# A change to a kernel

A Trainium2 kernel in raw Bass for eight cores. Each change is traced through the code before it is run; then its result is given, and at the end why.

## The inputs

From the reference program:

~~~python
kernel_name = 'mk_seq_preln_d1_jaxref_1024_1d2050'
def setup_inputs(seed: int = 0):
    np.random.seed(seed)
    _w = jnp.asarray
    def _L0_attn_setup():
        import jax, jax.numpy as jnp
        import numpy as np
        import math
        from functools import partial
        N_HEAD = 16
        CHUNK = 64
        key = jax.random.key(seed)
        ks = jax.random.split(key, 5)
        B, T, D = (4, 4096, 1024)
        s = 0.02
        return {'x': jax.random.normal(ks[0], (B, T, D), jnp.float32), 'Wq': jax.random.normal(ks[1], (D, D), jnp.float32) * s, 'Wk': jax.random.normal(ks[2], (D, D), jnp.float32) * s, 'Wv': jax.random.normal(ks[3], (D, D), jnp.float32) * s, 'Wo': jax.random.normal(ks[4], (D, D), jnp.float32) * s, 'alpha_raw': jnp.zeros((1, N_HEAD, 1, 1), jnp.float32), 'beta_raw': jnp.zeros((1, N_HEAD, 1, 1), jnp.float32)}
    _L0_attn_in = _L0_attn_setup()
    def _L0_ffn_setup():
        import jax, jax.numpy as jnp
        import numpy as np
        DM, NE, ES, ESZ = (1024, 16, 4, 64)
        BATCH, SEQ = (8, 2048)
        key = jax.random.key(seed)
        k = jax.random.split(key, 5)
        scale = 0.02
        return {'x': jax.random.normal(k[0], (BATCH, SEQ, DM), dtype=jnp.float32), 'controller': jax.random.normal(k[1], (DM, NE, ES), dtype=jnp.float32) * scale, 'f1': jax.random.normal(k[2], (DM, NE, ES, ESZ), dtype=jnp.float32) * scale, 'f2': jax.random.normal(k[3], (NE, ES, ESZ, DM), dtype=jnp.float32) * scale, 'bias': jax.random.normal(k[4], (NE, ES, ESZ), dtype=jnp.float32) * scale}
    _L0_ffn_in = _L0_ffn_setup()
    _d = {
        "L0_attn_x": _L0_attn_in["x"],
        "L0_attn_Wq": _L0_attn_in["Wq"],
        "L0_attn_Wk": _L0_attn_in["Wk"],
        "L0_attn_Wv": _L0_attn_in["Wv"],
        "L0_attn_Wo": _L0_attn_in["Wo"],
        "L0_attn_alpha_raw": _L0_attn_in["alpha_raw"],
        "L0_attn_beta_raw": _L0_attn_in["beta_raw"],
        "L0_ffn_controller": _L0_ffn_in["controller"],
        "L0_ffn_f1": _L0_ffn_in["f1"],
        "L0_ffn_f2": _L0_ffn_in["f2"],
        "L0_ffn_bias": _L0_ffn_in["bias"],
    }
    _x0 = _d["L0_attn_x"]
    _d["L0_attn_x"] = jax.random.normal(jax.random.fold_in(jax.random.key(seed), 1), (16, 2048, 1024), dtype=_x0.dtype)
    del _x0
    return _d
~~~

## The kernel

This version passes the check below. Parts that the changes do not touch are left out, as marked.

~~~python
import numpy as np
from contextlib import ExitStack
import concourse.bass as bass
import concourse.mybir as mybir
from concourse.bass_utils import run_bass_kernel_spmd
F32 = mybir.dt.float32
BF16 = mybir.dt.bfloat16
AF = mybir.ActivationFunctionType
ALU = mybir.AluOpType
AX = mybir.AxisListType.X
NCORE = 8
TC = 4096
D = 1024
NH = 16
NT = 32
NCONST = 16 * 14
PREP = 13
NY = 8
NR = 12
NPRE = 4
class Signal:
    def __init__(self, sem):
        self.sem = sem
        self.n = 0
    def on(self, ins, by=1):
        ins.then_inc(self.sem, by)
        self.n += by
        return self.n
def hrow(h):
    return (h % 2) * 8 + h // 2
def build_nc():
    nc = bass.Bass("TRN2", target_bir_lowering=False)
    ap = {}
    def din(name, shape):
        ap[name] = nc.dram_tensor(name, shape, F32, kind="ExternalInput").ap()
        return ap[name]
# ... lines 37 to 53 left out
    out_h = nc.dram_tensor("out", [TC, D], F32, kind="ExternalOutput").ap()
    x1_d = nc.dram_tensor("x1d", [TC, D], BF16, kind="Internal").ap()
    f1_d = nc.dram_tensor("f1d", [4096, D], BF16, kind="Internal").ap()
    f2_d = nc.dram_tensor("f2d", [4096, D], BF16, kind="Internal").ap()
    with ExitStack() as ctx:
        def sb(stack, name, shape, dt=BF16):
            return stack.enter_context(nc.sbuf_tensor(name, shape, dt))
        def ps(stack, name, shape, dt=F32):
            return stack.enter_context(nc.psum_tensor(name, shape, dt))
        def sem(name):
            return ctx.enter_context(nc.semaphore(name))
# ... lines 65 to 83 left out
def choice_load(y, env, n):
    y.dma_start(out=env["y_sb"][n % NY], in_=env["x1_d"][n * 128:n * 128 + 128, :]).then_inc(env["s_yx"][n % NY], 16)
def choice_stats(v, env, n):
    y, stat, bst = env["y_sb"][n % NY], env["s_ystat"], env["bst_y"]
    v.wait_ge(env["s_yx"][n % NY], 16 * (n // NY + 1))
    if n > 0:
        v.wait_ge(stat, 3 * n)
    if n > 1:
        v.wait_ge(env["s_yln"], 2 * n - 2)
    v.bn_stats(bst[:, 0:6], y[:, 0:512]).then_inc(stat, 1)
    v.bn_stats(bst[:, 6:12], y[:, 512:1024]).then_inc(stat, 1)
    v.wait_ge(stat, 3 * n + 2)
    v.bn_aggr(env["mv_y"][n % 2][:, 0:2], bst[:, 0:12]).then_inc(stat, 1)
def choice_ln(s, env, n):
    rstd, s_ln = env["rstd_y"][n % 2], env["s_yln"]
    s.wait_ge(env["s_ystat"], 3 * n + 3)
    if n > 1:
        s.wait_ge(env["s_y"], n - 1)
    s.activation(rstd[:, 0:1], env["mv_y"][n % 2][:, 1:2], AF.Ln, bias=env["cst"][:, 0:1]).then_inc(s_ln, 1)
    s.wait_ge(s_ln, 2 * n + 1)
    s.activation(rstd[:, 1:2], rstd[:, 0:1], AF.Exp, scale=-0.5).then_inc(s_ln, 1)
def choice_norm(v, env, n):
    y = env["y_sb"][n % NY]
    v.wait_ge(env["s_yln"], 2 * n + 2)
    v.tensor_scalar(y, y, env["mv_y"][n % 2][:, 0:1], env["rstd_y"][n % 2][:, 1:2],
                    ALU.subtract, ALU.mult).then_inc(env["s_y"], 1)
def phase_a(nc, ctx, sb, ps, sem, env):
    x_h, x1_d = env["x_h"], env["x1_d"]
# ... lines 112 to 136 left out
    s_q = sem("s_q")
    s_sq = sem("s_sq")
    s_kss = sem("s_kss")
    s_kmax = sem("s_kmax")
    s_rk = sem("s_rk")
    s_ktm = sem("s_ktm")
    s_tk = sem("s_tk")
    s_kfm = sem("s_kfm")
    s_ka = sem("s_ka")
    s_pg = sem("s_pg")
    s_g = sem("s_g")
    s_mask = sem("s_mask")
    s_pa = sem("s_pa")
    s_a = sem("s_a")
    s_ai = sem("s_ai")
    s_pb = sem("s_pb")
    s_b = sem("s_b")
    s_pw = sem("s_pw")
    s_w = sem("s_w")
    s_ph = sem("s_ph")
# ... lines 157 to 162 left out
    s_exp = sem("s_exp")
    s_ptm = sem("s_ptm")
    s_pden = sem("s_pden")
    s_lden = sem("s_lden")
# ... lines 167 to 170 left out
    s_o = sem("s_o")
    s_pwo = sem("s_pwo")
    s_x1 = sem("s_x1")
    with ExitStack() as pa:
# ... lines 175 to 178 left out
        mlo = sb(pa, "mlo", [128, 64])
        mup = sb(pa, "mup", [128, 64])
# ... lines 181 to 191 left out
        xn_fm = [sb(pa, f"xnf{b}", [128, 1024]) for b in range(2)]
        kaq_fm = [sb(pa, f"kaq{b}", [128, 2048]) for b in range(3)]
        kraw = sb(pa, "kraw", [128, 1024], F32)
        sq_sb = sb(pa, "sq_sb", [128, 1024], F32)
        kss = sb(pa, "kss", [128, 16], F32)
        rk = sb(pa, "rk", [128, 16], F32)
        k_tm = [sb(pa, f"kt{b}", [128, 1024]) for b in range(3)]
        k_fm = [sb(pa, f"kf{b}", [128, 1024]) for b in range(3)]
        v_tm = [sb(pa, f"vt{b}", [128, 1024]) for b in range(3)]
        g_sb = sb(pa, "g_sb", [128, 1024])
        A = [sb(pa, f"A{k}", [128, 1024]) for k in range(5)]
        AI5 = sb(pa, "AI5", [128, 1024])
        B = [sb(pa, f"B{k}", [128, 1024]) for k in range(5)]
        W = [sb(pa, f"W{k}", [128, 1024]) for k in range(2)]
        Wf = sb(pa, "Wf", [128, 1024])
        RHS = sb(pa, "RHS", [128, 1024])
        H_sb = sb(pa, "H_sb", [128, 1024])
        M_sb = sb(pa, "M_sb", [128, 1024])
        Ms_sb = sb(pa, "Ms_sb", [128, 1024])
        PT = [sb(pa, f"PT{b}", [128, 1024]) for b in range(2)]
        rden = sb(pa, "rden", [128, 1024], F32)
        Pn = sb(pa, "Pn", [128, 1024])
        o_fm = sb(pa, "o_fm", [128, 1024])
        x1_sb = [sb(pa, f"x1b{b}", [128, 1024]) for b in range(2)]
        psD0 = ps(pa, "psD0", [128, 512])
        psD1 = ps(pa, "psD1", [128, 512])
        psXY = ps(pa, "psXY", [128, 2048])
        psWW = ps(pa, "psW", [128, 1024])
        psX, psY, psW = psXY[:, 0:1024], psXY[:, 1024:2048], psWW[:, :]
        psT = psD0[:, :].bitcast(BF16)
        gram_scores = psXY[:, :].rearrange("p (h b c) -> p h b c", b=2, c=64)
        ka_fm = [kaq[:, 0:1024] for kaq in kaq_fm]
        q_fm = [kaq[:, 1024:2048] for kaq in kaq_fm]
        def heads(ap):
            return ap.rearrange("p (h c) -> p h c", c=64)
        def by_mask(m):
            return m[:, :].unsqueeze(1).broadcast_to([128, 16, 64])
        def home(h, s, k):
            return s if h % 2 == 0 or k % 2 == 0 else 1 - s
        def xbuf(t):
            return x_sb[(t + 3) % 7]
        def sync(y):
            def load_x(t, part):
                row = part // 2 * 2048 + t * 64 + part % 2 * 32
                y.dma_start(out=xbuf(t)[part * 32:part * 32 + 32, :], in_=x_h[row:row + 32, :]).then_inc(s_x[t % 7], 16)
            def store_x1(t, hf):
                y.wait_ge(s_x1, 2 * t + hf + 1)
                y.dma_start(out=x1_d[t * 128:t * 128 + 128, hf * 512:hf * 512 + 512],
                            in_=x1_sb[t % 2][:, hf * 512:hf * 512 + 512]).then_inc(s_x1st[t % 2], 16)
# ... lines 241 to 245 left out
            for i in range(0, NT + 3):
                if i + 3 < NT:
                    y.wait_ge(s_v, 2 * i + 1)
                    if i > 3:
                        y.wait_ge(s_x1, 2 * (i - 3))
                    load_x(i + 3, 0)
                    y.wait_ge(s_v, 2 * i + 2)
                    load_x(i + 3, 1)
                    y.wait_ge(s_q, 2 * i + 1)
                    load_x(i + 3, 2)
                    y.wait_ge(s_q, 2 * i + 2)
                    load_x(i + 3, 3)
                if i == NT:
                    y.wait_ge(s_x1, 2 * 28)
                    y.wait_ge(s_x1st[0], 32 * 3)
                    y.wait_ge(s_x1st[1], 32 * 3)
# ... lines 262 to 268 left out
        def pool(g):
# ... lines 270 to 289 left out
            def cast(u, part):
                if not 0 <= u < NT:
                    return
                w_h, w_d = (f1_h, f1_d) if part < 4 else (f2_h, f2_d)
                r, c = u * 128 + part % 4 // 2 * 64, part % 2 * 512
                g.dma_start(out=w_d[r:r + 64, c:c + 512], in_=w_h[r:r + 64, c:c + 512]).then_inc(s_cast, 16)
            for i in range(0, NT + 3):
                u, e, j = i - 2, i - 3, i - 1
                if 0 <= u < NT:
                    g.wait_ge(s_exp, u + 1)
                    g.tensor_tensor(heads(PT[u % 2][:, :]), heads(PT[u % 2][:, :]), by_mask(mj), ALU.mult).then_inc(s_ptm, 1)
                cast(u, 0)
                if 0 <= j < NT:
                    g.wait_ge(s_kfm, j + 1)
                    g.tensor_tensor(ka_fm[j % 3].rearrange("p (a t) -> p a t", a=8),
                                    k_fm[j % 3][:, :].rearrange("p (a t) -> p a t", a=8),
                                    nega[:, :].unsqueeze(2).broadcast_to([128, 8, 128]), ALU.mult).then_inc(s_ka, 1)
                if i < NT:
                    g.wait_ge(s_kraw, 2 * i + 2)
                    g.tensor_tensor(sq_sb[:], kraw[:], kraw[:], ALU.mult).then_inc(s_sq, 1)
                cast(u, 1)
                cast(u, 2)
                if 0 <= e < NT - 1:
                    g.wait_ge(s_m, e + 1)
                    g.tensor_tensor(Ms_sb[:, :].rearrange("p (s a c) -> p s a c", s=2, a=8),
                                    M_sb[:, :].rearrange("p (s a c) -> p s a c", s=2, a=8),
                                    b01[:, :].unsqueeze(1).unsqueeze(3).broadcast_to([128, 2, 8, 64]),
                                    ALU.mult).then_inc(s_ms, 1)
                cast(u, 3)
                if i < NT:
                    g.wait_ge(s_rk, 2 * i + 2)
                    g.tensor_tensor(heads(k_tm[i % 3][:, :]), heads(kraw[:, :]),
                                    rk[:, :].unsqueeze(2).broadcast_to([128, 16, 64]), ALU.mult).then_inc(s_ktm, 1)
                cast(u, 4)
                if 0 <= u < NT:
                    g.wait_ge(s_rec, u + 1)
                    if u > 0:
                        g.wait_ge(s_po, u)
                    g.tensor_tensor(Pn[:], PT[u % 2][:], rden[:], ALU.mult).then_inc(s_pn, 1)
                cast(u, 5)
                if 0 <= j < NT - 1:
                    g.wait_ge(s_g, j + 1)
                    g.tensor_tensor(heads(A[0][:, :]), heads(g_sb[:, :]), by_mask(mlo), ALU.mult).then_inc(s_mask, 1)
                cast(u, 6)
                if 0 <= j < NT - 1:
                    g.tensor_tensor(heads(B[0][:, :]), heads(g_sb[:, :]), by_mask(mup), ALU.mult).then_inc(s_mask, 1)
                cast(u, 7)
            g.wait_ge(s_cast, 16 * 8 * NT)
        def act(s):
            def ln_first(t):
                s.wait_ge(s_stat, 3 * t + 3)
                s.activation(rstd[:, 0:1], mv[:, 1:2], AF.Ln, bias=cst[:, 0:1]).then_inc(s_ln, 1)
            def ln_second(t):
                s.wait_ge(s_ln, 2 * t + 1)
                s.activation(rstd[:, 1:2], rstd[:, 0:1], AF.Exp, scale=-0.5).then_inc(s_ln, 1)
            def power_a(u, k, src):
                s.wait_ge(s_pa, 5 * u + k)
                s.copy(A[k][:], src).then_inc(s_a, 1)
            def power_b(u, k):
                s.wait_ge(s_pb, 4 * u + k)
                s.copy(B[k][:], psX).then_inc(s_b, 1)
            def k_half(i, hf):
                s.wait_ge(s_pk, 2 * i + hf + 1)
                s.copy(kraw[:, hf * 512:hf * 512 + 512], (psD0, psD1)[hf][:, :]).then_inc(s_kraw, 1)
            def v_half(i, hf):
                s.wait_ge(s_pv, 2 * i + hf + 1)
                s.copy(v_tm[i % 3][:, hf * 512:hf * 512 + 512], (psD0, psD1)[hf][:, :]).then_inc(s_v, 1)
            def q_half(i, hf):
                s.wait_ge(s_pq, 2 * i + hf + 1)
                s.copy(q_fm[i % 3][:, hf * 512:hf * 512 + 512], (psD0, psD1)[hf][:, :]).then_inc(s_q, 1)
            def o_copy(e):
                s.wait_ge(s_po, e + 1)
                s.copy(o_fm[:, :].rearrange("p (a s c) -> p s a c", a=8, s=2),
                       psY.rearrange("p (s a c) -> p s a c", s=2, a=8)).then_inc(s_o, 1)
            s.wait_ge(s_prep, 2)
            ln_first(0)
            ln_second(0)
            for i in range(-1, NT + 3):
# ... lines 368 to 392 left out
                if proj:
                    s.wait_ge(s_rk, 2 * i + 1)
                    s.activation(rk[:], rk[:], AF.Exp, scale=-0.5).then_inc(s_rk, 1)
                if i + 2 < NT:
                    ln_first(i + 2)
# ... lines 398 to 401 left out
                if attend:
                    s.wait_ge(s_pden, u + 1)
                    if u > 0:
                        s.wait_ge(s_pn, u)
                    s.activation(rden[:], psY, AF.Ln).then_inc(s_lden, 1)
                if i + 2 < NT:
                    ln_second(i + 2)
                if attend:
                    s.wait_ge(s_lden, u + 1)
                    s.activation(rden[:], rden[:], AF.Exp, scale=-1.0).then_inc(s_rec, 1)
                if i == -1:
                    s.wait_ge(s_const, NCONST)
                    s.activation(ab_sb[:, :], ab_sb[:, :], AF.Exp, scale=-1.0).then_inc(s_esig, 1)
                if 0 <= j < NT:
                    s.wait_ge(s_pg, j + 1)
                    if j < NT - 1:
                        s.copy(heads(g_sb[:, :]), gram_scores[:, :, 0, :]).then_inc(s_g, 1)
                    s.activation(heads(PT[j % 2][:, :]), gram_scores[:, :, 1, :], AF.Exp, scale=0.125).then_inc(s_exp, 1)
                if proj:
                    q_half(i, 1)
                if solve:
                    power_a(u, 4, psY)
                    power_b(u, 4)
                if i >= NT + 1:
                    choice_ln(s, env, 2 * (i - NT - 1))
                    choice_ln(s, env, 2 * (i - NT - 1) + 1)
        def pe(t):
            def k_part(i, hf, lo, hi):
                if lo == 0 and hf == 0:
                    t.wait_ge(s_xfm, i + 1)
                    if i > 3:
                        t.wait_ge(s_x1, 2 * (i - 4) + 1)
                    elif i > 0:
                        t.wait_ge(s_kfm, i)
                if lo == 0 and hf == 1:
                    if i > 3:
                        t.wait_ge(s_x1, 2 * (i - 4) + 2)
                    elif i > 0:
                        t.wait_ge(s_q, 2 * i)
                for kc in range(lo, hi):
                    ins = t.matmul((psD0, psD1)[hf][:, :], xn_fm[i % 2][:, kc * 128:(kc + 1) * 128],
                                   wk_sb[:, kc * 1024 + hf * 512:kc * 1024 + hf * 512 + 512],
                                   start=(kc == 0), stop=(kc == 7))
                if hi == 8:
                    ins.then_inc(s_pk, 1)
            def v_part(i, hf, lo, hi):
                if lo == 0:
                    t.wait_ge(s_kraw, 2 * i + hf + 1)
                for kc in range(lo, hi):
                    ins = t.matmul((psD0, psD1)[hf][:, :], xn_fm[i % 2][:, kc * 128:(kc + 1) * 128],
                                   wv_sb[:, kc * 1024 + hf * 512:kc * 1024 + hf * 512 + 512],
                                   start=(kc == 0), stop=(kc == 7))
                if hi == 8:
                    ins.then_inc(s_pv, 1)
            def x_turn(i):
                t.wait_ge(s_xn, i + 1)
                if i > 0:
                    t.wait_ge(s_v, 2 * i - 1)
                for kc in range(8):
                    ins = t.transpose(psT[:, kc * 128:(kc + 1) * 128], xn_tm[:, kc * 128:(kc + 1) * 128], ident_bf[:])
                ins.then_inc(s_tx, 1)
            def q_part(i, hf, lo, hi):
                if lo == 0:
                    if hf == 1:
                        t.wait_ge(s_v, 2 * i + 2)
                    elif i + 1 < NT:
                        t.wait_ge(s_xfm, i + 2)
                    else:
                        t.wait_ge(s_v, 2 * i + 1)
                for oc in range(lo, hi):
                    col = hf * 512 + oc * 128
                    for kc in range(8):
                        ins = t.matmul((psD0, psD1)[hf][:, oc * 128:oc * 128 + 128],
                                       wq_sb[:, kc * 1024 + col:kc * 1024 + col + 128],
                                       xn_fm[i % 2][:, kc * 128:(kc + 1) * 128],
                                       start=(kc == 0), stop=(kc == 7))
                if hi == 4:
                    ins.then_inc(s_pq, 1)
            def k_turn(i):
                t.wait_ge(s_ktm, i + 1)
                t.wait_ge(s_q, 2 * i + 1)
                for oc in range(8):
                    ins = t.transpose(psT[:, oc * 128:(oc + 1) * 128], k_tm[i % 3][:, oc * 128:(oc + 1) * 128],
                                      ident_bf[:])
                ins.then_inc(s_tk, 1)
            def wo_half(e, hf):
                t.wait_ge(s_o, e + 1)
                if hf == 0:
                    t.wait_ge(s_kfm, min(e + 4, NT))
                    if e + 3 >= NT:
                        t.wait_ge(s_x1, 2 * (e - 1) + 1)
                else:
                    t.wait_ge(s_q, 2 * min(e + 4, NT))
                    if e + 3 >= NT:
                        t.wait_ge(s_x1, 2 * (e - 1) + 2)
                for oc in range(8):
                    ins = t.matmul((psD0, psD1)[hf][:, :], o_fm[:, oc * 128:(oc + 1) * 128],
                                   wo_sb[:, oc * 1024 + hf * 512:oc * 1024 + hf * 512 + 512],
                                   start=(oc == 0), stop=(oc == 7))
                ins.then_inc(s_pwo, 1)
            def gram_and_scores(j):
                t.wait_ge(s_ka, j + 1)
                t.wait_ge(s_q, 2 * j + 2)
                if j > 0:
                    t.wait_ge(s_b, 4 * (j - 1) + 3)
                    t.wait_ge(s_lden, j)
                for h in range(NH):
                    r, hr = (h % 2) * 64, hrow(h)
                    for s in range(2):
                        c = (h // 2) * 128 + s * 64
                        ins = t.matmul(psXY[s * 64:s * 64 + 64, hr * 128:hr * 128 + 128], k_fm[j % 3][r:r + 64, c:c + 64],
                                       kaq_fm[j % 3][:, :].rearrange("p (b x) -> p b x", b=2)[r:r + 64, :, c:c + 64],
                                       start=True, stop=True, tile_position=(r, s * 64))
                ins.then_inc(s_pg, 1)
            def power(u, k, left, right, dst, width, s_done):
                for h in range(NH):
                    hr = hrow(h)
                    for s in range(2):
                        r, c = home(h, s, k) * 64, home(h, s, k + 1) * 64
                        ins = t.matmul(dst[c:c + 64, hr * 64:hr * 64 + width],
                                       left[k][r:r + 64, hr * 64:hr * 64 + 64],
                                       right[k][r:r + 64, hr * 64:hr * 64 + width],
                                       start=True, stop=True, tile_position=(r, c))
                ins.then_inc(s_done, 1)
            def power_a(u, k):
                if k == 1:
                    t.wait_ge(s_mask, 2 * u + 2)
                    if u > 0:
                        t.wait_ge(s_o, u)
                    power(u, 0, B, A, psY, 64, s_pa)
                elif k == 2 or k == 3:
                    t.wait_ge(s_b, 4 * u + k - 1)
                    power(u, k - 1, B, A, psX, 64, s_pa)
                elif k == 4:
                    if u + 2 < NT:
                        t.wait_ge(s_g, u + 2)
                    t.wait_ge(s_exp, u + 2)
                    power(u, 3, B, A, psY, 64, s_pa)
                else:
                    t.wait_ge(s_b, 4 * u + 4)
                    power(u, 4, B, A, psX, 32, s_pa)
            def power_b(u, k):
                if k == 1:
                    if u > 0:
                        t.wait_ge(s_ai, u)
                elif k < 4:
                    t.wait_ge(s_a, 4 * u + k)
                power(u, k - 1, A, B, psX, 64, s_pb)
            def factor(u, k):
                if k > 0:
                    t.wait_ge(s_w, 6 * u + k)
                elif u > 0:
                    t.wait_ge(s_m, u)
                def w_old(r, h):
                    if k == 0:
                        return k_tm[u % 3][r:r + 64, h * 64:h * 64 + 64]
                    return W[(k + 1) % 2][r:r + 64, hrow(h) * 64:hrow(h) * 64 + 64]
                if k < 5:
                    for par in range(2):
                        for half in range(2):
                            r, c = half * 64, (half if par == 0 else 1 - half) * 64
                            if k == 0:
                                old = k_tm[u % 3][:, :].rearrange("p (a b c) -> p b a c", a=8, b=2)[r:r + 64, par, :, :]
                            else:
                                old = W[(k + 1) % 2][r:r + 64, par * 512:par * 512 + 512]
                            t.matmul(psW[c:c + 64, par * 512:par * 512 + 512], ident_bf[r:r + 64, r:r + 64], old,
                                     start=True, stop=False, tile_position=(r, c), skip_group_check=True)
                if k == 0:
                    t.wait_ge(s_mask, 2 * u + 1)
                elif k < 5:
                    t.wait_ge(s_a, 4 * u + k)
                else:
                    t.wait_ge(s_ai, u + 1)
                left = A[k] if k < 5 else AI5
                for h in range(NH):
                    hr = hrow(h)
                    for s in range(2):
                        r, c = home(h, s, k) * 64, home(h, s, k + 1) * 64
                        ins = t.matmul(psW[c:c + 64, hr * 64:hr * 64 + 64], left[r:r + 64, hr * 64:hr * 64 + 64],
                                       w_old(r, h), start=(k == 5), stop=True, tile_position=(r, c),
                                       skip_group_check=True)
                ins.then_inc(s_pw, 1)
            def state_m(e):
                t.wait_ge(s_w, 6 * e + 6)
                t.wait_ge(s_rhs, e + 1)
                for h in range(NH):
                    p, hr = (h % 2) * 64, hrow(h)
                    for s in range(2):
                        c = s * 512 + (h // 2) * 64
                        ins = t.matmul(psW[p:p + 64, c:c + 64], RHS[s * 64:s * 64 + 64, hr * 64:hr * 64 + 64],
                                       Wf[s * 64:s * 64 + 64, hr * 64:hr * 64 + 64],
                                       start=True, stop=True, tile_position=(s * 64, p))
                ins.then_inc(s_pm, 1)
            def state_h(e):
                t.wait_ge(s_a, 4 * (e + 1) + 1)
                for h in range(NH):
                    p, hr = (h % 2) * 64, hrow(h)
                    for s in range(2):
                        c = s * 512 + (h // 2) * 64
                        ins = t.matmul(psY[p:p + 64, c:c + 64], Wf[s * 64:s * 64 + 64, hr * 64:hr * 64 + 64],
                                       RHS[s * 64:s * 64 + 64, hr * 64:hr * 64 + 64],
                                       start=True, stop=True, tile_position=(s * 64, p))
                ins.then_inc(s_ph, 1)
            def k_by_h(u):
                t.wait_ge(s_ka, u + 1)
                if u > 0:
                    t.wait_ge(s_h, u)
# ... lines 609 to 619 left out
            def row_sums(u):
                t.wait_ge(s_ptm, u + 1)
                if u < NT - 1:
                    t.wait_ge(s_rhs, u + 1)
                else:
                    t.wait_ge(s_o, u)
                for hf in range(2):
                    ins = t.matmul(psY[:, hf * 512:hf * 512 + 512], onesblk[:], PT[u % 2][:, hf * 512:hf * 512 + 512],
                                   start=True, stop=True)
                ins.then_inc(s_pden, 1)
            def o_value(u, s, h):
                p, hr = (h % 2) * 64, hrow(h)
                c = s * 512 + (h // 2) * 64
                return t.matmul(psY[p:p + 64, c:c + 64], v_tm[u % 3][s * 64:s * 64 + 64, h * 64:h * 64 + 64],
                                Pn[s * 64:s * 64 + 64, hr * 64:hr * 64 + 64],
                                start=False, stop=True, tile_position=(s * 64, p), skip_group_check=True)
            def queries(e):
                if e < NT - 1:
                    t.wait_ge(s_a, 4 * e + 4)
                else:
                    t.wait_ge(s_lden, e + 1)
                if e > 0:
                    t.wait_ge(s_ms, e)
# ... lines 643 to 651 left out
            def values(e):
                t.wait_ge(s_pn, e + 1)
                t.wait_ge(s_pqm, e + 1)
                for h in range(NH):
                    o_value(e, 0, h)
                    ins = o_value(e, 1, h)
                ins.then_inc(s_po, 1)
            t.wait_ge(s_ident, 16)
            for i in range(-1, NT + 3):
# ... lines 661 to 715 left out
                    power_b(u, 3)
                    factor(u, 1)
                if attend:
                    row_sums(u)
                if proj:
                    q_part(i, 1, 0, 2)
                    k_turn(i)
                if solve:
                    factor(u, 2)
                if 0 <= i - 1 < NT:
                    gram_and_scores(i - 1)
                if proj:
                    q_part(i, 1, 2, 4)
                if i == 3:
                    t.wait_ge(s_wo, 16)
                if ends:
                    wo_half(e, 0)
                if solve:
                    power_a(u, 4)
                    factor(u, 3)
                    power_b(u, 4)
                if ends:
                    wo_half(e, 1)
        def dve(v):
            def stats(t):
                xt = xbuf(t)
                v.wait_ge(s_x[t % 7], 64 * (t // 7 + 1))
                if t > 0:
                    v.wait_ge(s_ln, 2 * t)
                v.bn_stats(bst[:, 0:6], xt[:, 0:512]).then_inc(s_stat, 1)
                v.bn_stats(bst[:, 6:12], xt[:, 512:1024]).then_inc(s_stat, 1)
            def gather_stats(t):
                v.wait_ge(s_stat, 3 * t + 2)
                v.bn_aggr(mv[:, 0:2], bst[:, 0:12]).then_inc(s_stat, 1)
            def normal(t):
                v.wait_ge(s_ln, 2 * t + 2)
                if t > 0:
                    v.wait_ge(s_tx, t)
                v.tensor_scalar(xn_tm[:], xbuf(t)[:], mv[:, 0:1], rstd[:, 1:2],
                                ALU.subtract, ALU.mult).then_inc(s_xn, 1)
            def factor(u, k):
                v.wait_ge(s_pw, 6 * u + k + 1)
                v.tensor_copy((Wf if k == 5 else W[k % 2])[:], psW[:, 0:1024]).then_inc(s_w, 1)
            def x1_half(e, hf):
                if hf == 0:
                    if e > 1:
                        v.wait_ge(s_x1st[e % 2], 32 * (e // 2))
                v.wait_ge(s_pwo, 2 * e + hf + 1)
                v.tensor_add(x1_sb[e % 2][:, hf * 512:hf * 512 + 512], xbuf(e)[:, hf * 512:hf * 512 + 512],
                             (psD0, psD1)[hf][:, :]).then_inc(s_x1, 1)
            prep = Signal(s_prep)
            prep.on(v.memset(ones3[:], 1.0))
# ... lines 768 to 770 left out
            normal(0)
            prep.on(v.memset(onesblk[:], 0.0))
            prep.on(v.memset(H_sb[:], 0.0))
            prep.on(v.memset(M_sb[:], 0.0))
            zero = prep.on(v.memset(Ms_sb[:], 0.0))
            v.wait_ge(s_prep, zero)
            prep.on(v.memset(onesblk[0:64, 0:64], 1.0))
            prep.on(v.memset(onesblk[64:128, 64:128], 1.0))
            for i in range(-1, NT + 3):
                u, e = i - 2, i - 3
                proj = 0 <= i < NT
                solve = 0 <= u < NT - 1
                ends = 0 <= e < NT
                state = 0 <= e < NT - 1
                if state:
                    v.wait_ge(s_pa, 5 * e + 5)
                    v.tensor_tensor(heads(AI5[:, :])[:, :, 0:32], heads(psX)[:, :, 0:32],
                                    eye2[:, 0:32].unsqueeze(1).broadcast_to([128, 16, 32]), ALU.add).then_inc(s_ai, 1)
                    factor(e, 4)
# ... lines 790 to 798 left out
                if 0 <= e < NT - 2:
                    v.wait_ge(s_ph, e + 1)
                    v.tensor_add(H_sb[:], H_sb[:], psY).then_inc(s_h, 1)
                if proj:
                    v.wait_ge(s_sq, i + 1)
                    v.reduce_sum(kss[:, :].unsqueeze(2), heads(sq_sb[:, :]), axis=AX).then_inc(s_kss, 1)
                if i + 1 < NT:
                    v.wait_ge(s_tx, i + 2)
# ... lines 807 to 814 left out
                if solve:
                    v.wait_ge(s_pkh, u + 1)
                    v.tensor_add(RHS[:, :].rearrange("p (b a c) -> p b a c", b=2, a=8),
                                 v_tm[u % 3][:, :].rearrange("p (a b c) -> p b a c", a=8, b=2),
                                 psY.rearrange("p (b a c) -> p b a c", b=2, a=8)).then_inc(s_rhs, 1)
                    factor(u, 1)
                if proj:
                    v.wait_ge(s_tk, i + 1)
                    v.tensor_copy(k_fm[i % 3][:], psT).then_inc(s_kfm, 1)
                if solve:
                    factor(u, 2)
                if i == NT + 2:
                    choice_norm(v, env, 0)
                    choice_norm(v, env, 1)
                    choice_stats(v, env, 2)
                if ends:
                    x1_half(e, 0)
                if i == NT + 1:
                    choice_stats(v, env, 0)
                if i == NT + 2:
                    choice_stats(v, env, 3)
# ... lines 836 to 863 left out
def phase_b(nc, ctx, sb, ps, sem, env):
# ... lines 865 to 879 left out
    s_pg = sem("b_pg")
# ... lines 881 to 895 left out
    with ExitStack() as pb:
        R = sb(pb, "R", [128, 65536])
# ... lines 898 to 905 left out
        P = [ps(pb, f"P{b}", [128, 1024]) for b in range(4)]
# ... lines 907 to 919 left out
        def place(e):
            return R_expert[:, :, e // 32, :, e % 32, :]
        def half_tiles(ap):
            return ap.rearrange("p (c t g) -> p c t g", c=4, t=32)
        def gather_place(n, q):
            return R_tile[:, 4 * q:4 * q + 4, n % 16, :, :].rearrange("p cb h r -> p h cb r")
        def gathered_ps(q):
            return P[q % 2][:, 0:1024].rearrange("p (h cb r) -> p h cb r", h=2, cb=4)
        def slot(p):
            r = p % NR
            if r >= 10:
                return env["xy_sb"][r - 8][:, :].bitcast(BF16)
            at = (0, 1, 4, 5, 6, 7, 8, 9, 2, 3)[r] * 2048
            return ring[:, at:at + 2048]
        def w1(p):
            return slot(p)[:, 0:1024]
        def w2(p):
            return slot(p)[:, 1024:2048]
        def landed(m):
            p = m % 32
            return 32 * (m // 32 * ((31 - p % NR) // NR + 1) + p // NR + 1)
        def sync(y):
            def load_y(n):
                if n >= NY:
                    y.wait_ge(s_pg, 4 * (n - NY + 1))
                choice_load(y, env, n)
            def load_pair(m):
                p = m % 32
                if p >= NR:
                    y.wait_ge(s_pf2, 2 * (m - NR + 1))
                y.dma_start(out=w1(p), in_=f1_d[p * 128:p * 128 + 128, :]).then_inc(s_w[p % NR], 16)
                y.dma_start(out=w2(p), in_=f2_d[p * 128:p * 128 + 128, :]).then_inc(s_w[p % NR], 16)
            def load_xs(n):
                if n % 16 >= 4:
                    y.wait_ge(s_outf, n - 3)
                y.dma_start(out=xs_sb[n % 4], in_=x1_d[n * 128:n * 128 + 128, :]).then_inc(s_xs[n % 4], 16)
            def store(n):
                y.wait_ge(s_outf, n + 1)
                y.dma_start(out=out_h[n * 64:n * 64 + 64, :], in_=outf_sb[n % 3][0:64, :]).then_inc(s_out[n % 3], 16)
                y.dma_start(out=out_h[2048 + n * 64:2048 + n * 64 + 64, :],
                            in_=outf_sb[n % 3][64:128, :]).then_inc(s_out[n % 3], 16)
            for n in range(6, NY):
                load_y(n)
            for half in range(2):
# ... lines 964 to 970 left out
                for k in range(2):
                    y.wait_ge(s_pg, 4 * (16 * half + 14 + 2 * k))
                    load_pair(32 * half + 10 + k)
                for p in range(NR, 32):
# ... lines 975 to 988 left out
        def pool(g):
            def select(n):
                g.wait_ge(s_permT, n + 1)
                if n > 2:
                    g.wait_ge(s_pg, 4 * (n - 2))
                    g.wait_ge(s_tps, n - 2)
                g.tensor_tensor(psel_sb[n % 3][:, :].rearrange("p (e g) -> p e g", g=4),
                                permT_sb[:, :].unsqueeze(2).broadcast_to([128, 64, 4]),
                                gmask_sb[:, :].unsqueeze(1).broadcast_to([128, 64, 4]),
                                ALU.mult).then_inc(s_psel, 1)
            for half in range(2):
                for j in range(16):
                    select(16 * half + j)
        def act(s):
            def gathered(n, q):
                s.wait_ge(s_pg, 4 * n + q + 1)
                h = 1 if q == 3 else 2
                s.copy(gather_place(n, q)[:, 0:h, :, :], gathered_ps(q)[:, 0:h, :, :]).then_inc(s_ga, 1)
            def relu(m):
                s.wait_ge(s_pf1, m + 1)
                if m > 1:
                    s.wait_ge(s_pf2, 2 * (m - 1))
                s.activation(inner_sb[m % 2][:], psF[m % 2], AF.Relu,
                             bias=bias_sb[:, m % 32:m % 32 + 1]).then_inc(s_relu, 1)
            for half in range(2):
                for j in range(-2, 18):
                    n = 16 * half + j
                    if 0 <= j - 2:
                        gathered(n - 2, 0)
                        gathered(n - 2, 1)
                        gathered(n - 2, 2)
                    if NPRE <= j + 4 < 16:
                        choice_ln(s, env, n + 4)
                    if 0 <= j - 2:
                        gathered(n - 2, 3)
                relu(32 * half)
                for p in range(32):
                    m = 32 * half + p
                    if p + 1 < 32:
                        relu(m + 1)
                    for hf in range(2):
                        u = 2 * m + hf
                        s.wait_ge(s_pf2, u + 1)
                        s.copy(place(2 * p + 1)[:, 4 * hf:4 * hf + 4, :, :],
                               half_tiles(P[u % 3][:, 512:1024])).then_inc(s_ia, 1)
                    if half == 0 and 17 <= p < 17 + 3 * NPRE and p % 3 == 2:
                        choice_ln(s, env, 16 + (p - 17) // 3)
                for tl in range(16):
                    n = 16 * half + tl
                    for k in (1, 3):
                        s.wait_ge(s_pt, 4 * n + k + 1)
                        s.copy(rows_sb[k], rows_ps[k]).then_inc(s_sa, 1)
        def pe(t):
            def y_turn(n):
                t.wait_ge(s_y, n + 1)
                if n > 0:
                    t.wait_ge(s_yf, n)
                for c in range(8):
                    ins = t.transpose(psYT[:, c * 128:(c + 1) * 128], y_sb[n % NY][:, c * 128:(c + 1) * 128], ident_bf[:])
                ins.then_inc(s_ty, 1)
            def logits(n):
                t.wait_ge(s_yf, n + 1)
                if n > 0:
                    t.wait_ge(s_perm, n)
                for c in range(8):
                    t.matmul(psL, ctrl_sb[:, c * 64:(c + 1) * 64], yf_sb[n % 2][:, c * 128:(c + 1) * 128],
                             start=(c == 0), stop=False)
                t.matmul(psL, ones3[:], tie_sb[:], start=False, stop=True).then_inc(s_log, 1)
            def perm_turn(n):
                t.wait_ge(s_perm, n + 1)
                if n > 0:
                    t.wait_ge(s_permT, n)
                t.transpose(psPT, perm_sb[:], ident_bf[0:64, 0:64]).then_inc(s_tp, 1)
            def psel_turn(n):
                t.wait_ge(s_psel, n + 1)
                if n > 0:
                    t.wait_ge(s_pselT, n)
                for b in range(2):
                    ins = t.transpose(psST[:, b * 128:(b + 1) * 128], psel_sb[n % 3][:, b * 128:(b + 1) * 128],
                                      ident_bf[:])
                ins.then_inc(s_tps, 1)
            def gather(n, q):
                if 4 * n + q > 1:
                    t.wait_ge(s_ga, 4 * n + q - 1)
                if n > 0 and q == 1:
                    t.wait_ge(s_gv, n)
                for cc in range(2):
                    for h in range(2):
                        ins = t.matmul(P[q % 2][:, h * 512 + cc * 256:h * 512 + cc * 256 + 256],
                                       y_sb[n % NY][h * 64:h * 64 + 64, (2 * q + cc) * 128:(2 * q + cc) * 128 + 128],
                                       psel_sb[n % 3][h * 64:h * 64 + 64, :],
                                       start=True, stop=True, tile_position=(h * 64, 0))
                ins.then_inc(s_pg, 1)
            def layer1(m):
                t.wait_ge(s_w[m % 32 % NR], landed(m))
                if m > 1:
                    t.wait_ge(s_relu, m - 1)
                for c in range(8):
                    for j in range(2):
                        ins = t.matmul(psF[m % 2][j * 64:j * 64 + 64, :],
                                       w1(m % 32)[:, c * 128 + j * 64:c * 128 + j * 64 + 64],
                                       place(2 * (m % 32) + j)[:, c, :, :],
                                       start=(c == 0), stop=(c == 7), tile_position=(0, j * 64))
                ins.then_inc(s_pf1, 1)
# ... lines 1093 to 1106 left out
            def rows(n, k):
                if n % 16 > 0:
                    if k % 2 == 0:
                        t.wait_ge(s_sv, 2 * (n - 1) + k // 2 + 1)
                    else:
                        t.wait_ge(s_sa, 2 * (n - 1) + k // 2 + 1)
                for c in range(8):
                    ins = t.transpose(rows_ps[k][:, c * 128:(c + 1) * 128],
                                      R_tile[:, 2 * c + k // 2, n % 16, k % 2, :], ident_bf[:])
                ins.then_inc(s_pt, 1)
# ... lines 1117 to 1177 left out
        def dve(v):
            def add_x1(n):
                v.wait_ge(s_psc, n + 1)
                v.wait_ge(s_xs[n % 4], 16 * (n // 4 + 1))
                if n > 2:
                    v.wait_ge(s_out[n % 3], 32 * (n // 3))
                v.tensor_add(outf_sb[n % 3], xs_sb[n % 4], P[n % 2][:, 0:1024]).then_inc(s_outf, 1)
            for half in range(2):
                for j in range(-2, 18):
                    n = 16 * half + j
                    if NPRE <= j + 3 < 16:
                        choice_norm(v, env, n + 3)
                    if j + 2 < 16:
                        v.wait_ge(s_ty, n + 3)
                        v.tensor_copy(yf_sb[n % 2][:], psYT).then_inc(s_yf, 1)
                    if NPRE <= j + 4 < 16:
                        choice_stats(v, env, n + 4)
                    if 0 <= j + 1 < 16:
                        v.wait_ge(s_log, n + 2)
                        v.reduce_max(mx_sb[:, :].unsqueeze(2), log3, axis=AX).then_inc(s_max, 1)
                        v.wait_ge(s_max, n + 2)
                        if n + 1 > 0:
                            v.wait_ge(s_tp, n + 1)
                        v.tensor_tensor(perm_sb[:, :].rearrange("p (a b) -> p a b", b=16), log3,
                                        mx_sb[:, :].unsqueeze(2).broadcast_to([64, 8, 16]),
                                        ALU.is_equal).then_inc(s_perm, 1)
                    if 0 <= j < 16:
                        v.wait_ge(s_tp, n + 1)
                        if n > 0:
                            v.wait_ge(s_psel, n)
                        v.tensor_copy(permT_sb[:], psPT).then_inc(s_permT, 1)
                    if 0 <= j - 1 < 16:
                        v.wait_ge(s_tps, n)
                        v.tensor_copy(pselT_sb[:, ((n - 1) % 16) * 256:((n - 1) % 16) * 256 + 256],
                                      psST).then_inc(s_pselT, 1)
                    if 0 <= j - 2:
                        v.wait_ge(s_pg, 4 * (n - 2) + 4)
                        v.tensor_copy(gather_place(n - 2, 3)[:, 1, :, :], gathered_ps(3)[:, 1, :, :]).then_inc(s_gv, 1)
                for p in range(32):
                    m = 32 * half + p
                    for hf in range(2):
                        u = 2 * m + hf
                        v.wait_ge(s_pf2, u + 1)
                        v.tensor_copy(place(2 * p)[:, 4 * hf:4 * hf + 4, :, :],
                                      half_tiles(P[u % 3][:, 0:512])).then_inc(s_iv, 1)
                    if half == 0 and 16 <= p < 16 + 3 * NPRE and p % 3 == 1:
                        choice_stats(v, env, 16 + (p - 16) // 3)
                    if half == 0 and 18 <= p < 18 + 3 * NPRE and p % 3 == 0:
                        choice_norm(v, env, 16 + (p - 18) // 3)
                for tl in range(16):
                    n = 16 * half + tl
                    for k in (0, 2):
                        v.wait_ge(s_pt, 4 * n + k + 1)
                        v.tensor_copy(rows_sb[k], rows_ps[k]).then_inc(s_sv, 1)
                        if tl > 0 and k == 2:
                            add_x1(n - 1)
                add_x1(16 * half + 15)
# ... lines 1235 to 1240 left out
def _in_parts(a, n):
    parts = []
    for _ in range(n):
        parts.append((a.view(np.uint32) & np.uint32(0xFFFF0000)).view(np.float32))
        a = a - parts[-1]
    return parts
def _consts():
    ident = np.eye(128, dtype=np.float32)
    maskj = np.triu(np.ones((64, 64), np.float32))
    masklo = np.tril(np.ones((64, 64), np.float32), -1)
    maskup = np.triu(np.ones((64, 64), np.float32), 1)
    tie = np.tile(np.linspace(0.0, 1e-6, 16, dtype=np.float32), 8)
    tie = np.stack(_in_parts(tie, 3))
    gmask = (np.arange(128)[:, None] % 64 // 16 == np.arange(4)[None, :]).astype(np.float32)
    return ident, maskj, masklo, maskup, tie, gmask
def _by_parity(raw):
    r = np.asarray(raw, np.float32).reshape(8, 2)
    return np.ascontiguousarray(np.repeat(r.T, 64, axis=0))
# ... lines 1259 to 1288 left out
~~~

## The check

Each version is built for the chip and then run in the instruction-level simulator with its race detector on. The run must end, and the outputs must be finite and agree with the reference within bounds. A version can fail by a data race, a semaphore race, a deadlock, NaN or inf, wrong values, a read of memory that it has not written, or a refusal by the build. The simulator fills memory that was never written with NaN and refuses most reads of bytes that still belong to an earlier tile.

## Change 1, to the kernel above

~~~diff
--- before.py
+++ after.py
@@ -144,7 +144,6 @@
     s_kfm = sem("s_kfm")
     s_ka = sem("s_ka")
     s_pg = sem("s_pg")
-    s_g = sem("s_g")
     s_mask = sem("s_mask")
     s_pa = sem("s_pa")
     s_a = sem("s_a")
@@ -198,7 +197,6 @@
         k_tm = [sb(pa, f"kt{b}", [128, 1024]) for b in range(3)]
         k_fm = [sb(pa, f"kf{b}", [128, 1024]) for b in range(3)]
         v_tm = [sb(pa, f"vt{b}", [128, 1024]) for b in range(3)]
-        g_sb = sb(pa, "g_sb", [128, 1024])
         A = [sb(pa, f"A{k}", [128, 1024]) for k in range(5)]
         AI5 = sb(pa, "AI5", [128, 1024])
         B = [sb(pa, f"B{k}", [128, 1024]) for k in range(5)]
@@ -327,12 +325,7 @@
                         g.wait_ge(s_po, u)
                     g.tensor_tensor(Pn[:], PT[u % 2][:], rden[:], ALU.mult).then_inc(s_pn, 1)
                 cast(u, 5)
-                if 0 <= j < NT - 1:
-                    g.wait_ge(s_g, j + 1)
-                    g.tensor_tensor(heads(A[0][:, :]), heads(g_sb[:, :]), by_mask(mlo), ALU.mult).then_inc(s_mask, 1)
                 cast(u, 6)
-                if 0 <= j < NT - 1:
-                    g.tensor_tensor(heads(B[0][:, :]), heads(g_sb[:, :]), by_mask(mup), ALU.mult).then_inc(s_mask, 1)
                 cast(u, 7)
             g.wait_ge(s_cast, 16 * 8 * NT)
         def act(s):
@@ -414,8 +407,6 @@
                     s.activation(ab_sb[:, :], ab_sb[:, :], AF.Exp, scale=-1.0).then_inc(s_esig, 1)
                 if 0 <= j < NT:
                     s.wait_ge(s_pg, j + 1)
-                    if j < NT - 1:
-                        s.copy(heads(g_sb[:, :]), gram_scores[:, :, 0, :]).then_inc(s_g, 1)
                     s.activation(heads(PT[j % 2][:, :]), gram_scores[:, :, 1, :], AF.Exp, scale=0.125).then_inc(s_exp, 1)
                 if proj:
                     q_half(i, 1)
@@ -534,7 +525,7 @@
                     power(u, k - 1, B, A, psX, 64, s_pa)
                 elif k == 4:
                     if u + 2 < NT:
-                        t.wait_ge(s_g, u + 2)
+                        t.wait_ge(s_mask, 2 * (u + 2))
                     t.wait_ge(s_exp, u + 2)
                     power(u, 3, B, A, psY, 64, s_pa)
                 else:
@@ -777,7 +768,7 @@
             prep.on(v.memset(onesblk[0:64, 0:64], 1.0))
             prep.on(v.memset(onesblk[64:128, 64:128], 1.0))
             for i in range(-1, NT + 3):
-                u, e = i - 2, i - 3
+                u, e, j = i - 2, i - 3, i - 1
                 proj = 0 <= i < NT
                 solve = 0 <= u < NT - 1
                 ends = 0 <= e < NT
@@ -823,6 +814,10 @@
                     v.tensor_copy(k_fm[i % 3][:], psT).then_inc(s_kfm, 1)
                 if solve:
                     factor(u, 2)
+                if 0 <= j < NT - 1:
+                    v.wait_ge(s_pg, j + 1)
+                    v.tensor_tensor(heads(A[0][:, :]), gram_scores[:, :, 0, :], by_mask(mlo), ALU.mult).then_inc(s_mask, 1)
+                    v.tensor_tensor(heads(B[0][:, :]), gram_scores[:, :, 0, :], by_mask(mup), ALU.mult).then_inc(s_mask, 1)
                 if i == NT + 2:
                     choice_norm(v, env, 0)
                     choice_norm(v, env, 1)
~~~

### Trace

1. The diff, hunk by hunk.
   - `s_g = sem("s_g")` is dropped.
   - `g_sb` (SBUF, [128,1024] bf16) is dropped.
   - Pool loses `wait_ge(s_g, j + 1)` and the two mask products that write `A[0]` and `B[0]` and increment `s_mask`.
   - ACT loses the copy of `gram_scores[:, :, 0, :]` into `g_sb` with its `s_g` increment. The Exp of `gram_scores[:, :, 1, :]` stays.
   - PE `power_a` with k == 4 waits `s_mask >= 2 * (u + 2)` in place of `s_g >= u + 2`.
   - DVE defines `j = i - 1`.
   - DVE gains, after `factor(u, 2)`, a wait `s_pg >= j + 1` and two `tensor_tensor` products. These read `gram_scores[:, :, 0, :]` in PSUM with `mlo` and `mup`, write `A[0]` and `B[0]`, and increment `s_mask`.

2. Removed names. In the printed lines `s_g` is read by Pool, incremented by ACT and waited on by PE, and all three uses are gone. `g_sb` was written by ACT and read by Pool, and both are gone. Parts of act, pool, queries and dve are left out, so another use there cannot be excluded, but none shows. SBUF shrinks by 2 KiB per partition.

3. `s_mask` counting. Each j in 0..30 adds two, now from DVE: `A[0]` first, then `B[0]`. After j = 0 the value is 2, after j = 15 it is 32, and after j = 30 it is 62. The waiters are `factor(u, 0)` at 2u+1 (A ready), `power_a(u, 1)` at 2u+2 (both ready), and `power_a(u, 4)` at 2(u+2). For u = 0 at i = 2 the last needs 4, which j = 1 of the same i supplies. For u = 29 at i = 31 it needs 62, supplied by j = 30. For u = 30, `u + 2 < NT` is false and there is no wait. One engine produces all increments, so no wait can be met by the wrong one.

4. Does DVE's new wait close a cycle? Take i = 2 (u = 0, j = 1). DVE blocks on `s_pg >= 2` after its `factor(0, 2)`. On PE, `gram_and_scores(1)` follows `factor(0, 2)`, and its waits are `s_ka >= 2`, `s_q >= 4`, `s_b >= 3` and `s_lden >= 1`.
   - `s_ka` 2 comes from Pool after `s_kfm >= 2`, which DVE gave at i = 1.
   - `s_q` 4 comes from ACT at the previous trip.
   - `s_lden` 1 follows `row_sums(0)`, earlier on PE.
   - `s_b` 3 is the copy of `power_b(0, 3)`, also issued earlier on PE.

   None of these needs DVE work placed after the new block. `k_turn(2)` also precedes gram on PE, and DVE consumed its `s_tk` before the new wait. The later `x1_half(e, 0)` needs `wo_half(e, 0)`, and PE reaches that after gram without any mask wait. PE's `power_a(0, 4)` needs `s_mask` 4, which DVE gives before `x1_half`. At i = 1, u = -1: DVE waits `s_pg >= 1`, and gram(0) needs `s_ka` 1 and `s_q` 2. At i = 31 the same shape holds with j = 30; at i = 32, j = 31 fails the guard. No cycle shows.

5. Write-after-read on `A[0]` and `B[0]`. Pool's old write was held by `s_g`, hence by `s_pg`. DVE's is held by `s_pg >= j + 1` directly. The readers for the older tile u = j - 1 are `power_a(u, 1)`, `power_b(u, 1)` and `factor(u, 0)`. In the printed trip `factor(u, 1)`, `power_b(u, 3)` and `factor(u, 2)` precede gram, and those depend on the k = 1 powers. The Trainium skill's TensorE page states that matmuls start and complete in program order, so the `s_pg` increment implies these reads ended.

6. Are `mlo` and `mup` loaded before DVE reads them? Their loading is in left-out lines. ACT waits `s_const` for `NCONST` at i = -1, ahead of `q_half(0, ·)`; gram(0) waits `s_q >= 2`, and DVE waits gram's `s_pg`. If the masks are among the 14 constants counted, the chain covers them. Whether they are cannot be read here; the printed lines show no gap.

7. Operand legality. Each product has one PSUM input (fp32), one SBUF input broadcast over 16 heads, and an SBUF bf16 output, all [128, 16, 64]. Vector may take one tensor from PSUM. The product is formed in fp32 and rounded to bf16; with 0/1 masks this equals the old copy-then-mask values.

8. Is `psXY` overwritten while DVE still reads? Gram(j)'s b = 0 data was formerly freed by `s_g`; now DVE frees it through `s_mask`. `power_a(u, 4)` writes `psY` only after `s_mask >= 2(u+2)`, that is, after both products of j = u + 1. `power_b(u, 4)` and later writes follow on PE. For j = 0 at i = 1 there is no solve; the first visible writer is `power_a(0, 1)` at i = 2, waiting `s_mask >= 2`. `power_b(0, 1)` needs `B[0]` too and has no wait of its own for it, so it must follow. The exact call order is left out. For j >= 1 the b = 1 data is still covered by `s_exp`.

9. What runs beside the new reads? ACT at the same trip does `s.wait_ge(s_pg, j + 1)` and then Exp over `gram_scores[:, :, 1, :]`. DVE does `v.wait_ge(s_pg, j + 1)` and then reads `gram_scores[:, :, 0, :]`. Do they share banks? `gram_scores` is `psXY` seen as (h, b, c) with b = 2, c = 64, so index h of the view occupies columns 128h to 128h+127: b = 0 in the first 64, b = 1 in the last 64. A bank holds 512 fp32, hence four heads with both halves. Both engines therefore walk all four banks in all 128 partitions, starting at head 0, interleaved 64 columns by 64 columns.

10. Does anything order the two? ACT waits on no `s_mask`, and DVE does not wait on `s_exp` before its products. The single event `s_pg` releases both. In the older text ACT made both reads in sequence on its own queue, and Pool never touched PSUM. At i = 1 (j = 0), with no solve work on either engine, both can already be parked on `s_pg >= 1`. The Trainium skill's PSUM page states that ScalarE-read with VectorE-read on the same bank and quadrant raises `PSUM_COLLISION`, even at disjoint columns, and returns wrong data. The new pair is that case at each of 31 tiles.

11. Does the rest of the kernel run such pairs? In phase B, `gathered(n, 3)` gives ACT `[:, 0:1]` and DVE `[:, 1]`, where h steps by 512 columns, so each has its own bank. The `place` copies split `P[u%3]` at column 512, again by bank. So nothing printed shows that a shared-bank pair has been accepted.

12. Weighing. Counts, deadlock, values and operand rules close. The unordered ACT and DVE reads of the same four banks at `s_pg >= j + 1` do not; they first meet at j = 0. Both reads are harmless as data, so the remaining doubt is whether the detector reports read against read. The forecast is a PSUM bank conflict between the Exp and the first mask product.

Verdict before the run: it fails with a data race (chance of passing: 30 in 100).

### Result

The version failed with a data race.

~~~text
PsumBankConflict: PSUM bank conflict (core 0): DVE READ(psXY) and the earlier Activation READ(psXY) both use PSUM bank 2, partitions 0-31, and nothing orders them: the earlier instruction is Activation instruction #25 and engine DVE is only synchronized with Activation instructions through #23.
Prior Instruction I-1200 : ACT Activation out=[dt.bfloat16@PT0_set:[[1024, 128], [1, 1024]]] in=[dt.float32@psXY_set+64:[[2048, 128], [128, 16], [1, 64]], 0, 0.125, 0] func=ActivationFunctionType.Exp  update:S[s_exp]++1
Current Instruction I-29979 : DVE TensorTensor out=[dt.bfloat16@A0_set:[[1024, 128], [1, 1024]]] in=[dt.float32@psXY_set:[[2048, 128], [128, 16], [1, 64]], dt.bfloat16@mlo_set:[[64, 128], [0, 16], [1, 64]]] op=AluOpType.mult  update:S[s_mask]++1
~~~

## Trying a fix

Steps 9 and 10 found it: Activation I-1200 (Exp, `psXY_set+64`) and DVE I-29979 (`mlo` product) meet unordered in bank 2, partitions 0-31. Exp must wait for both products; this order keeps `s_exp` covering both halves' reads. Phase B's printed pairs use separate banks.

~~~diff
--- before.py
+++ after.py
@@ -408,4 +408,6 @@
                 if 0 <= j < NT:
                     s.wait_ge(s_pg, j + 1)
+                    if j < NT - 1:
+                        s.wait_ge(s_mask, 2 * j + 2)
                     s.activation(heads(PT[j % 2][:, :]), gram_scores[:, :, 1, :], AF.Exp, scale=0.125).then_inc(s_exp, 1)
                 if proj:
~~~

The wait puts Exp(j) after both products: counts run from 2 to 62, and j = 31 has none. The new risk is a cycle, but `k_turn(i)` and `factor(u, 2)` precede gram on PE, and the printed DVE waits before the products need nothing after Exp(j). Left-out DVE stats, PE call order and mask loading remain smaller doubts. Chance of passing: 87 in 100.

The patched version passed the check.

The pass confirms that the added wait removes the reported conflict, in the simulator and not on a chip. The patch cures the fault: for j up to 30, Exp(j) starts only after both mask products. The second product reads the same banks as the first, so Exp has to wait for it too. A wait in DVE for `s_exp >= j + 1` before the products was another place for the order. The forecast leaned on left-out lines for the DVE stats, the PE call order and the mask loading.

## Why change 1 failed

The rule comes from the message and from the Trainium skill's PSUM page: two engines may not use one bank and quadrant unordered, even for reads of disjoint columns. Before the change, ACT read both halves of `gram_scores` one after the other on its own queue, so no second engine read the output of `gram_and_scores(j)`.

A run of the failing version on the chip would be at risk: the page reports that ScalarE and VectorE reads of one bank and quadrant that overlap in time raise `PSUM_COLLISION` and mostly return wrong data.

The trace in hindsight. The forecast was right. Steps 9 and 10 decided it. Step 12 is false in "Both reads are harmless as data": the skill page says colliding readers mostly get wrong data, as step 10 itself notes. The result settles step 12's doubt whether the detector reports read against read: it does. Steps 6 and 8 rested partly on left-out lines (mask loading, order of the power calls); the failure does not test them, but the patched version passed with those lines as they were. The recounts hold: 62 for the last `s_mask`, 31 tiles, four banks.

To carry over. When a PSUM read moves from one engine to another, check which banks and 32-partition quadrants the read now shares with another engine's reads or writes, not just which columns, and whether a wait orders them; one semaphore releasing both is not an order.
